# A change to a kernel

A Trainium2 kernel in raw Bass for eight cores. Each change is traced through the code before it is run; then its result is given, and at the end why.

## The reference

~~~python
import numpy as np
import jax
import jax.numpy as jnp
def _softmax(x, axis=-1):
    return jax.nn.softmax(x, axis=axis)
def _gelu(x):
    return jax.nn.gelu(x, approximate=True)
def _silu(x):
    return jax.nn.silu(x)
def _sigmoid(x):
    return jax.nn.sigmoid(x)
def _layernorm(x, axis=-1, eps=1e-05):
    m = jnp.mean(x, axis=axis, keepdims=True)
    v = jnp.var(x, axis=axis, keepdims=True)
    return (x - m) / jnp.sqrt(v + eps)
def _scatter_add(tgt, idx, src, axis=0):
    return tgt.at[idx].add(src)
def _segment_sum(src, seg, n):
    return jax.ops.segment_sum(src, seg, n)
kernel_name = 'mk_recurrent_d1_jaxref_r4_aa565d'
def setup_inputs(seed: int=0):
    np.random.seed(seed)
    _w = jnp.asarray
    def _L0_attn_setup():
        import jax, jax.numpy as jnp
        import numpy as np
        DIM = 512
        N_HEADS = 32
        N_KV_HEADS = 8
        HEAD_DIM = DIM // N_HEADS
        ROPE_BASE = 10000.0
        BATCH = 2
        SEQ = 512
        def _rope_cos_sin(seq_len, dtype=jnp.float32):
            inv_freq = 1.0 / ROPE_BASE ** (jnp.arange(0, HEAD_DIM, 2, dtype=jnp.float32) / HEAD_DIM)
            pos = jnp.arange(seq_len, dtype=jnp.float32)
            freqs = pos[:, None] * inv_freq[None, :]
            return (jnp.cos(freqs).astype(dtype), jnp.sin(freqs).astype(dtype))
        def _apply_rope(x, cos, sin):
            cos = cos[None, None, :, :]
            sin = sin[None, None, :, :]
            x_even = x[..., ::2]
            x_odd = x[..., 1::2]
            rot_even = x_even * cos - x_odd * sin
            rot_odd = x_even * sin + x_odd * cos
            out = jnp.stack((rot_even, rot_odd), axis=-1)
            return out.reshape(x.shape)
        key = jax.random.key(seed)
        ks = jax.random.split(key, 5)
        s = 0.02
        return {'x': jax.random.normal(ks[0], (BATCH, SEQ, DIM), dtype=jnp.float32), 'wq': jax.random.normal(ks[1], (DIM, N_HEADS * HEAD_DIM), dtype=jnp.float32) * s, 'wk': jax.random.normal(ks[2], (DIM, N_KV_HEADS * HEAD_DIM), dtype=jnp.float32) * s, 'wv': jax.random.normal(ks[3], (DIM, N_KV_HEADS * HEAD_DIM), dtype=jnp.float32) * s, 'wo': jax.random.normal(ks[4], (DIM, DIM), dtype=jnp.float32) * s}
    _L0_attn_in = _L0_attn_setup()
    def _L0_ffn_setup():
        import jax, jax.numpy as jnp
        import numpy as np
        key = jax.random.key(seed)
        k1, k2, k3, k4 = jax.random.split(key, 4)
        B, S, D_IN, D_OUT = (4, 1024, 512, 512)
        x = jax.random.normal(k1, (B, S, D_IN), dtype=jnp.float32)
        weight = jax.random.normal(k2, (D_OUT, D_IN), dtype=jnp.float32) * 0.02
        scale_weight = jax.random.uniform(k3, (D_OUT,), dtype=jnp.float32, minval=0.5, maxval=1.5)
        bias = jax.random.normal(k4, (D_OUT,), dtype=jnp.float32) * 0.02
        return {'x': x, 'weight': weight, 'scale_weight': scale_weight, 'bias': bias}
    _L0_ffn_in = _L0_ffn_setup()
    _d = {'L0_attn_x': _L0_attn_in['x'], 'L0_attn_wq': _L0_attn_in['wq'], 'L0_attn_wk': _L0_attn_in['wk'], 'L0_attn_wv': _L0_attn_in['wv'], 'L0_attn_wo': _L0_attn_in['wo'], 'L0_ffn_weight': _L0_ffn_in['weight'], 'L0_ffn_scale_weight': _L0_ffn_in['scale_weight'], 'L0_ffn_bias': _L0_ffn_in['bias']}
    _x0 = _d['L0_attn_x']
    _d['L0_attn_x'] = jax.random.normal(jax.random.fold_in(jax.random.key(seed), 1), (8, 1024, 512), dtype=_x0.dtype)
    del _x0
    return _d
def reference(L0_attn_x, L0_attn_wq, L0_attn_wk, L0_attn_wv, L0_attn_wo, L0_ffn_weight, L0_ffn_scale_weight, L0_ffn_bias):
    def _L0_attn_ref(x, wq, wk, wv, wo):
        import jax, jax.numpy as jnp
        import numpy as np
        DIM = 512
        N_HEADS = 32
        N_KV_HEADS = 8
        HEAD_DIM = DIM // N_HEADS
        ROPE_BASE = 10000.0
        BATCH = 2
        SEQ = 512
        def _rope_cos_sin(seq_len, dtype=jnp.float32):
            inv_freq = 1.0 / ROPE_BASE ** (jnp.arange(0, HEAD_DIM, 2, dtype=jnp.float32) / HEAD_DIM)
            pos = jnp.arange(seq_len, dtype=jnp.float32)
            freqs = pos[:, None] * inv_freq[None, :]
            return (jnp.cos(freqs).astype(dtype), jnp.sin(freqs).astype(dtype))
        def _apply_rope(x, cos, sin):
            cos = cos[None, None, :, :]
            sin = sin[None, None, :, :]
            x_even = x[..., ::2]
            x_odd = x[..., 1::2]
            rot_even = x_even * cos - x_odd * sin
            rot_odd = x_even * sin + x_odd * cos
            out = jnp.stack((rot_even, rot_odd), axis=-1)
            return out.reshape(x.shape)
        b, s, _ = x.shape
        q = (x @ wq).reshape(b, s, N_HEADS, HEAD_DIM).transpose(0, 2, 1, 3)
        k = (x @ wk).reshape(b, s, N_KV_HEADS, HEAD_DIM).transpose(0, 2, 1, 3)
        v = (x @ wv).reshape(b, s, N_KV_HEADS, HEAD_DIM).transpose(0, 2, 1, 3)
        cos, sin = _rope_cos_sin(s, x.dtype)
        q = _apply_rope(q, cos, sin)
        k = _apply_rope(k, cos, sin)
        rep = N_HEADS // N_KV_HEADS
        if rep > 1:
            k = jnp.repeat(k, rep, axis=1)
            v = jnp.repeat(v, rep, axis=1)
        scores = jnp.einsum('bhqd,bhkd->bhqk', q, k) / HEAD_DIM ** 0.5
        causal = jnp.tril(jnp.ones((s, s), dtype=bool))
        scores = jnp.where(causal[None, None], scores, -jnp.inf)
        probs = jax.nn.softmax(scores, axis=-1)
        out = jnp.einsum('bhqk,bhkd->bhqd', probs, v)
        out = out.transpose(0, 2, 1, 3).reshape(b, s, DIM)
        return out @ wo
    def _L0_ffn_ref(x, weight, scale_weight, bias):
        import jax, jax.numpy as jnp
        import numpy as np
        w = weight * scale_weight[:, None]
        out = jnp.einsum('bsi,oi->bso', x, w) + bias
        return out
    x = L0_attn_x
    xn = _layernorm(x, axis=-1)
    s = _L0_attn_ref(xn, L0_attn_wq, L0_attn_wk, L0_attn_wv, L0_attn_wo)
    g = _silu(_L0_ffn_ref(xn, L0_ffn_weight, L0_ffn_scale_weight, L0_ffn_bias))
    x = x + s * g
    return x
_drawn_inputs = setup_inputs
def setup_inputs(seed=0):
    import zlib
    import numpy as np
    out = dict(_drawn_inputs(seed))
    spreads = {}
    factors = {'L0_attn_wq': 8.0,
     'L0_attn_wk': 8.0,
     'L0_attn_wv': 8.0,
     'L0_attn_wo': 8.0,
     'L0_ffn_weight': 8.0,
     'L0_ffn_scale_weight': 8.0,
     'L0_ffn_bias': 64.0}
    for name, (base, spread) in spreads.items():
        noise = np.random.default_rng([zlib.crc32(name.encode()), seed]).standard_normal(out[name].shape)
        drawn = base * np.exp(spread * noise) if base else spread * noise
        out[name] = jnp.asarray(drawn.astype(out[name].dtype))
    for name, factor in factors.items():
        out[name] = (out[name] * factor).astype(out[name].dtype)
    return out
~~~

## The kernel

This version passes the check below. Parts that the changes do not touch are left out, as marked.

~~~python
from contextlib import ExitStack
import concourse.bass as bass
from concourse import mybir
F32 = mybir.dt.float32
BF16 = mybir.dt.bfloat16
ALU = mybir.AluOpType
ACT = mybir.ActivationFunctionType
AX = mybir.AxisListType
CORES, S, D = 8, 1024, 512
P = 128
BANK = 512
HD = 16
KV, R = 8, 4
NC = D // P
NT = S // P
HALF = S // 2
HT = NT // 2
EPS = 1e-5
LOWEST = -3.0e38
# ... lines 20 to 25 stand in the diff
LAG = 2
ST_BANKS, BANKS = 3, 4
KROWS = P // 2
QUADS = [(s, kt) for s in range(STEPS) for kt in range(HT * (s // KV + 1))]
FIRST = [min(z for z, q in enumerate(QUADS) if q[0] == s) for s in range(STEPS)] + [len(QUADS)]
NZ = len(QUADS)
DIAGONAL = {z: n for n, z in enumerate(z for z, (s, kt) in enumerate(QUADS) if kt >= HT * (s // KV))}
def columns(z):
# ... lines 34 to 48 stand in the diff
M_LATER = 2
MUL_SLOT = 1
BT_SLOT = 4
REL_ACT = 0.33
# ... lines 53 to 68 stand in the diff
_k = [("C", ("K", 0), c) for c in range(2 * NC)]
PROLOGUE = ([("T", 0), ("T", 1)] + _k[:K_A] + [("T", 2)] + _k[K_A:K_B] + [("T", 3)] + _k[K_B:]
            + projection([("E", 0, 0), ("O", 0, 0), ("E", 0, 1), ("O", 0, 1)])
            + [("WT", 0), ("WT", 1)] + projection([("V", 0)]) + [("WT", 2), ("WT", 3)] + projection([("F", 0)])
            + woven(projection([("F", 1), ("F", 2)])[:A0_CHUNKS], a_units(0))
            + projection([("F", 1), ("F", 2), ("F", 3)])[A0_CHUNKS:M0_AT] + [("M", 0)]
            + woven(projection([("F", 1), ("F", 2), ("F", 3)])[M0_AT:], a_units(1)[:EARLY_A]))
FILL = [[] for _ in range(NZ)]
def spread(ops, first, last):
    for i, o in enumerate(ops):
        FILL[first + i * (last - first) // len(ops)].append(o)
# ... lines 80 to 88 left out
for t in range(HT, NT):
    FILL[0].append(("T", t))
spread(projection([("K", 1), ("E", 1, 0), ("O", 1, 0)]), K1_FIRST, Q_DONE)
spread(projection([("E", 1, 1), ("O", 1, 1), ("V", 1)] + [("F", t) for t in range(HT, NT)]), Q_DONE, FIRST[KV])
# ... lines 93 to 96 left out
       + [("C", ("WP", t), c) for t in range(HT + 2, WHOLE) for c in range(NC - 1)]
       + [("C", ("WF", WHOLE), c) for c in range(TAIL_FROM)], WP_FIRST, NZ)
A_LAST = FIRST[STEPS - 2] + 1
A_RATE = [RATE0] * 2 + [1.0] * (A_LAST - 2)
# ... lines 101 to 107 stand in the diff
        _z += 1
    A_SLOTS[_z].append(_o)
    A_END[_o[1]] = _z
    _done += _c
A_START = {s: min(z for z in range(NZ) if ("A", s, 0) in A_SLOTS[z]) for s in range(2, STEPS)}
O_SLOT = [FIRST[s + 1] - 1 + LAG for s in range(STEPS)]
SMALL, M_SLOT = {}, {}
for s in range(1, STEPS):
    assert A_END[s] + 3 <= FIRST[s], s
    M_SLOT[s] = A_END[s] + (M_LATER if A_END[s] + M_LATER + 3 <= FIRST[s] else 1)
    SMALL.setdefault(M_SLOT[s], []).append(("M", s))
# ... lines 119 to 125 stand in the diff
            done += took(o)
    placed += [(M_AT, o) for o in SMALL.get(z, [])]
    return [o for _, o in sorted(placed, key=lambda e: e[0])]
GROUPS = [(0, 2, NZ - 3), (2, HT, NZ - 1)]
GROUP_OF = {t: g for g, (a, b, _) in enumerate(GROUPS) for t in range(a, b)}
# ... lines 131 to 135 left out
A_READY = {piece: n for n, piece in enumerate([("BT", p) for p in range(KV - 1)]
                                              + [("BT", KV - 1, g) for g in range(len(GROUPS))])}
SLOTS = [slot_ops(z) for z in range(NZ)]
ORDER = PROLOGUE + [o for ops in SLOTS for o in ops] + TAIL
SA_AT = {o: n for n, o in enumerate(o for o in ORDER if o[0] in ("T", "WT", "A", "M") and o not in ACT_T)}
# ... lines 141 to 148 left out
def place_banks():
    now, vector, release = 0, 0, {}
    free, holds = [0] * (BANKS + ST_BANKS), [None] * (BANKS + ST_BANKS)
    cost = {"C": 850, "PV": 900, "ST": 200, "T": 250, "WT": 250, "M": 60}
    for z, ops in [(-1, PROLOGUE)] + list(enumerate(SLOTS)) + [(NZ, TAIL)]:
        inside = 0 <= z < NZ
        if z == FIRST[STEPS - 1] + LAG:
            b = min(range(BANKS), key=lambda i: free[i])
            BANK_OF["last sums"], BEFORE["last sums"], free[b] = b, holds[b], 2e9
# ... lines 158 to 164 stand in the diff
            if piece not in BANK_OF:
                b = min(range(BANKS + (ST_BANKS if o[:2] == ("A", 0) else 0)), key=lambda i: free[i])
                now = max(now, min(free[b], now + 600))
                BANK_OF[piece], BEFORE[piece], holds[b] = b, holds[b], piece
            b = BANK_OF[piece]
            if o[0] == "C":
                free[b] = 1e9 if inside or o[2] < LAST_CHUNK[piece] else now + 3500
                if inside and o[2] == LAST_CHUNK[piece]:
                    after = len(SLOTS[z + 1]) if z + 1 < NZ else 1
# ... lines 174 to 180 stand in the diff
ACT_SIDE, DVE_SIDE, POOL_SIDE, SP_SIDE = ({z: [] for z in range(NZ + 6)} for _ in range(4))
TILE_JOBS = {0: (("K", 0),), 3: (("K", 1),)}
for hf in range(2):
    for i in range(2):
# ... lines 185 to 187 left out
for m in (3, 4, 5):
    for job in TILE_JOBS[m]:
        ACT_SIDE[JOB_END[job] + 1].append(("EVAC", job))
# ... lines 191 to 213 left out
for kind, tiles in (("W", range(HT)), ("WP", range(HT, WHOLE))):
    for t in tiles:
        z = JOB_END[kind, t]
        DVE_SIDE[z + 1].append((kind, t))
        POOL_SIDE[z + 1].append((kind, t))
        if kind == "W":
            SP_SIDE[z + 3].append(("OUT", t))
for s in range(1, STEPS):
    DVE_SIDE[A_END[s]] += [("S", s, step) for step in range(4 + s // KV)]
    SP_SIDE[M_SLOT[s]].insert(0, ("MLOAD", s))
    if s >= QBUF:
        z = max(FIRST[s - QBUF + 1], STORE_SLOT[4 + (s % KV) // 4] + 1 if s >= KV else 0)
        assert z + 2 <= A_START[s]
# ... lines 227 to 233 stand in the diff
        def psum(name, shape):
            return ctx.enter_context(nc.psum_tensor(name, shape, F32))
        def sem(name):
            return ctx.enter_context(nc.semaphore(name))
        q_parts = nc.dram_tensor("q_parts", [2, 2, 3, 2, P, HALF], BF16, kind="Internal").ap()
        k_parts = nc.dram_tensor("k_parts", [2, 3, 2, KROWS, HALF], BF16, kind="Internal").ap()
        st = psum("st", [P, ST_BANKS, BANK])
        pp = psum("pp", [P, BANKS, BANK])
        o_ps = psum("o_ps", [P, BANK])
        q_stack = sb("q_stack", [P, QBUF, R * HALF], BF16)
        k_stack = sb("k_stack", [P, 2, KV, HALF], BF16)
        probs = sb("probs", [P, PBUF, R, BANK])
        w_qk = sb("w_qk", [P, NC, 5, P])
        w_v = sb("w_v", [P, NC, P])
        w_o = sb("w_o", [P, NC, D])
        w_f = sb("w_f", [P, NC, D])
# ... lines 250 to 256 stand in the diff
        x_t = sb("x_t", [P, NT, D])
        xn = sb("xn", [P, 2, D])
        stats = sb("stats", [P, NT, 6])
        mean_var = sb("mean_var", [P, NT, 2])
        rstd = sb("rstd", [P, NT])
        xn_T = sb("xn_T", [P, NC, HALF])
        ev = sb("ev", [P, 2, 2, HALF])
        turn = sb("turn", [P, 2, 2, HALF])
        parts = sb("parts", [P, 2, 3, 2, HALF], BF16)
        v_ones = sb("v_ones", [P, NT, KV, 2 * HD])
        mp = sb("mp", [P, 2, R, 8])
        m_rest = sb("m_rest", [P, R, HT])
        m_parts = sb("m_parts", [P, 3, R, HT], BF16)
        m_rows = sb("m_rows", [P, P], BF16)
        o_sb = sb("o_sb", [P, 2, HALF])
        r_sum = sb("r_sum", [P, HALF // 32])
        a_pair = sb("a_pair", [P, 2, HALF])
        a_T = sb("a_T", [P, NC, HALF])
        y_f = sb("y_f", [P, 2, D])
        gate = sb("gate", [P, NT, D])
# ... lines 277 to 279 left out
        raw_k = probs[:, 2, 0, :].rearrange("p (c n) -> p c n", c=NC)
        x_loaded = [sem(f"x_loaded{t}") for t in range(NT)]
        wk_loaded, wq_loaded, wv_loaded = sem("wk_loaded"), sem("wq_loaded"), sem("wv_loaded")
# ... lines 283 to 288 stand in the diff
        rstd_done = sem("rstd_done")
        normed = sem("normed")
        pj_full = sem("pj_full")
        act_read = sem("act_read")
        dve_read = sem("dve_read")
        turned = sem("turned")
        turned_copied = sem("turned_copied")
        roped = [sem(f"roped{m}") for m in range(6)]
        part_copied = [sem(f"part_copied{m}") for m in range(6)]
        split = [sem(f"split{m}") for m in range(6)]
        stored = [[sem(f"stored{m}_{c}") for c in range(3 if m in IN_PARTS else 1)] for m in range(6)]
        k_loaded = [sem(f"k_loaded{hf}") for hf in range(2)]
        q_loaded = [sem(f"q_loaded{i}") for i in range(QBUF)]
        m_loaded = [sem(f"m_loaded{i}") for i in range(QBUF)]
        sa_full = sem("sa_full")
        sa_free = sem("sa_free")
        m_step = sem("m_step")
        st_full = sem("st_full")
        exp_done = sem("exp_done")
        masked = sem("masked")
        pv_done = sem("pv_done")
        o_copied = sem("o_copied")
        o_turned = sem("o_turned")
        divided, last_divided = sem("divided"), sem("last_divided")
        a_ready = sem("a_ready")
        r_done = sem("r_done")
        y_done = sem("y_done")
        tanh_done = sem("tanh_done")
        first_gates, gate_done = sem("first_gates"), sem("gate_done")
        added, finished = sem("added"), sem("finished")
        out_stored = sem("out_stored")
        block = ctx.enter_context(nc.Block())
        def wait_read(eng, piece):
            if piece in SA_AT:
                eng.wait_ge(sa_free, SA_AT[piece] + 1)
            elif piece in TURNED:
                eng.wait_ge(turned_copied, TURNED[piece] + 1)
            elif piece in ACT_JOBS:
                eng.wait_ge(act_read, ACT_JOBS.index(piece) + 1)
            else:
                eng.wait_ge(dve_read, DVE_JOBS.index(piece) + 1)
        def bank_of(piece):
            b = BANK_OF[piece]
            return pp[:, b, :] if b < BANKS else st[:, b - BANKS, :]
# ... lines 333 to 336 left out
        def columns_of(op):
            first, last = GROUPS[op[2]][:2] if len(op) > 2 else (0, HT)
# ... lines 339 to 341 left out
        def divide_step(eng, queue, op, done):
# ... lines 343 to 348 left out
            queue.tensor_tensor(blocks(a_pair[:, pair % 2, :], cols)[:, :, side * HD:(side + 1) * HD],
                                blocks(o_t[:, n % 2, :], cols)[:, :, 0:HD],
                                r_sum[:, b, None].to_broadcast([P, b.stop - b.start, HD]), ALU.mult).then_inc(done, 1)
        def wait_turned(eng, piece):
            if piece in TURNED:
                eng.wait_ge(turned, TURNED[piece] + 1)
            else:
                eng.wait_ge(sa_full, SA_AT[piece] + 1)
# ... lines 357 to 362 left out
        def rope_step(eng, queue, m, step, mine):
# ... lines 364 to 376 left out
            else:
# ... lines 378 to 381 left out
                queue.tensor_tensor(ev[rows, b, 1, :], turn[rows, mine, 0, :], turn[rows, mine, 1, :],
                                    ALU.add).then_inc(roped[m], 1)
# ... lines 384 to 390 left out
        def _(sp):
            def side(name):
                kind, n = name[0], name[1]
                if kind == "STORE":
# ... lines 395 to 398 left out
                    if c.stop == 3:
                        sp.wait_ge(split[n], 2)
                    else:
                        sp.wait_ge(part_copied[n], c.stop)
                    sp.dma_start(dst[c].rearrange("c e p t -> p (c e) t"),
                                 parts[rows, n % 2, c].rearrange("p c e t -> p (c e) t")).then_inc(stored[n][c.start], 16)
                elif kind == "KLOAD":
                    src = k_parts[n].rearrange("c e (i h) t -> c (e i) (h t)", i=8)
                    first_row = (0, 3 * HD, 5 * HD)
                    for c in ((2, 1, 0) if len(name) == 2 else name[2]):
                        for done in stored[3 * n][:3 - c]:
                            sp.wait_ge(done, 16)
                        rows = slice(first_row[c], first_row[c] + HD * (3 - c))
                        sp.dma_start(k_stack[rows, n].rearrange("r h t -> r (h t)"),
                                     src[0:3 - c].rearrange("c r t -> r c t")).then_inc(k_loaded[n], 16)
                elif kind == "QLOAD":
                    hf, g = divmod(n, KV)
                    if n >= QBUF:
# ... lines 417 to 422 stand in the diff
                        rows = slice(first_row[c], first_row[c] + HD * (3 - c))
                        sp.dma_start(q_stack[rows, n % QBUF, :],
                                     src[c][:, None, :].to_broadcast([HD, 3 - c, R * HALF])).then_inc(
                                         q_loaded[n % QBUF], 16)
                elif kind == "MLOAD":
                    sp.wait_ge(sa_free, SA_AT["M", n] + 1)
                    for c in range(3):
# ... lines 430 to 435 stand in the diff
                    elif n in POOL_FINAL:
                        sp.wait_ge(added, WHOLE + 1 + POOL_FINAL.index(n))
                    else:
                        sp.wait_ge(finished, [t for t in range(HT, NT) if t not in POOL_FINAL].index(n) + 1)
                    sp.dma_start(out[n * P:(n + 1) * P, :], x_t[:, n, :]).then_inc(out_stored, 16)
            for t in range(2):
                sp.dma_start(x_t[:, t, :], x[t * P:(t + 1) * P, :]).then_inc(x_loaded[t], 16)
            sp.dma_start(raw_k, wk.rearrange("(c p) n -> p c n", p=P)).then_inc(wk_loaded, 16)
            for t in range(2, HT):
                sp.dma_start(x_t[:, t, :], x[t * P:(t + 1) * P, :]).then_inc(x_loaded[t], 16)
            sp.dma_start(raw_q, wq.rearrange("(c p) n -> p c n", p=P)).then_inc(wq_loaded, 16)
            sp.dma_start(cos_sin[0:KROWS, 1, :, :], rope_k[0]).then_inc(table_loaded[1], 16)
            sp.dma_start(cos_sin[:, 0, :, :], rope_q[0]).then_inc(table_loaded[0], 16)
            for t in range(HT, NT):
                sp.dma_start(x_t[:, t, :], x[t * P:(t + 1) * P, :]).then_inc(x_loaded[t], 16)
            with nc.allow_non_contiguous_dma(reason="512 scales, once"):
                sp.dma_start(scale_c[:, :], wscale.rearrange("(c p) -> p c", p=P)).then_inc(wf_loaded, 16)
            sp.dma_start(raw_f, wf.rearrange("(c p) n -> p c n", p=P)).then_inc(wf_loaded, 16)
            sp.dma_start(w_v[:, :, :], wv.rearrange("(c p) n -> p c n", p=P)).then_inc(wv_loaded, 16)
            sp.dma_start(bias_bc[:, :], wbias.rearrange("(a n) -> a n", a=1).to_broadcast([P, D])).then_inc(
                bias_loaded, 16)
            wo_rows = wo.rearrange("(c s h d) n -> s h d c n", c=NC, s=2, h=R)
# ... lines 458 to 467 stand in the diff
            sp.wait_ge(roped[1], 5)
            sp.wait_ge(roped[2], 5)
            sp.dma_start(cos_sin[:, 0, :, :], rope_q[1]).then_inc(table_loaded[0], 16)
# ... lines 471 to 475 left out
            sp.wait_ge(out_stored, 16 * NT)
        @block.tensor
        def _(pe):
            def strips(to, stationary, moving, start, stop):
                for j in range(0, P, 32):
                    mm = nc.tensor.matmul(to[j:j + 32, :], stationary[:, j:j + 32], moving, start=start, stop=stop)
                return mm
            def chunk(job, c):
# ... lines 484 to 498 left out
                if kind == "F":
                    pe.wait_ge(sa_free, SA_AT["WT", c] + 1)
                    mm = strips(pp[:, bank, :], xn_T[:, c, k % HT * P:(k % HT + 1) * P], w_f[:, c, :], start, stop)
                elif kind == "V":
                    if start:
                        pe.wait_ge(wv_loaded, 16)
                    for i in range(NC):
                        mm = strips(pp[:, bank, c * P:(c + 1) * P], xn_T[:, i, c * P:(c + 1) * P], w_v[:, i, :],
                                    i == 0, i == NC - 1)
                elif kind in "KEO":
# ... lines 509 to 511 left out
                    mm = strips(pp[:, bank, tokens], w_qk[:, c % NC, tile, :], xn_T[:, c % NC, tokens], start, stop)
                else:
                    pe.wait_ge(a_ready, 1 + A_READY[{"W": ("BT", c), "WP": ("BT", KV // 2 + c),
                                                     "WF": ("BT", KV // 2 + c) if c < NC - 1 else
                                                           ("BT", KV - 1, GROUP_OF[k % HT])}[kind]])
                    pe.wait_ge(wo_loaded, 16 * 2 * R)
                    mm = strips(pp[:, bank, :], a_T[:, c, k % HT * P:(k % HT + 1) * P], w_o[:, c, :], start, stop)
                if c == LAST_CHUNK[job]:
                    mm.then_inc(pj_full, 1)
            def small(op):
                kind, n = op[0], op[1]
                bank = BANK_OF[op]
                if BEFORE[op]:
# ... lines 525 to 538 stand in the diff
                    for j in range(0, 3 * R * HT, 32):
                        rows = slice(j, min(j + 32, 3 * R * HT))
                        mm = nc.tensor.matmul(pp[rows, bank, 0:P], turned_parts[:, rows], ident16[:, :],
                                              start=True, stop=True)
                    mm.then_inc(sa_full, 1)
                elif kind == "T":
                    pe.wait_ge(normed, n + 1)
                    for c in range(NC):
                        mm = nc.tensor.transpose(pp[:, bank, c * P:(c + 1) * P], xn[:, n % 2, c * P:(c + 1) * P],
                                                 ident[:, :])
                    mm.then_inc(turned if op in TURNED else sa_full, 1)
                else:
                    pe.wait_ge(wf_scaled, NC)
                    for c in range(NC):
                        mm = nc.tensor.transpose(pp[:, bank, c * P:(c + 1) * P], raw_f[:, c, n * P:(n + 1) * P],
                                                 ident[:, :])
                    mm.then_inc(sa_full, 1)
            def scores(z, h):
                s, kt = QUADS[z]
                first, n = columns(z)
                unit = R * z + h
                if z == FIRST[s] and h == 0:
                    pe.wait_ge(m_loaded[s % QBUF], 48 * (s // QBUF + 1))
                if unit >= ST_BANKS:
                    pe.wait_ge(exp_done, unit - ST_BANKS + 1)
                strips(st[:, unit % ST_BANKS, 0:n],
                       k_stack[0:ROWS, kt // HT, s % KV, kt % HT * P:(kt % HT + 1) * P],
                       q_stack[0:ROWS, s % QBUF, h * HALF + first:h * HALF + first + n], True, True).then_inc(st_full, 1)
            def weigh(z):
                s, kt = QUADS[z]
                first, n = columns(z)
                if z == FIRST[s]:
                    wait_read(pe, ("V", s // KV))
# ... lines 572 to 575 left out
                else:
                    pe.wait_ge(exp_done, R * (z + 1))
                if s == STEPS - 1:
                    if z == FIRST[s]:
                        wait_read(pe, BEFORE["last sums"])
                    for g, (a, b, last) in enumerate(GROUPS):
                        a, b = max(a * P, first), b * P
                        if a >= b:
                            continue
                        for h in range(R):
                            mm = nc.tensor.matmul(sums_of(g)[32 * h:32 * h + 32, a:b], v_ones[:, kt, s % KV, :],
                                                  probs[:, z % PBUF, h, a - first:b - first], start=(kt == 0),
                                                  stop=(z == last))
                else:
                    for h in range(R):
                        mm = nc.tensor.matmul(o_ps[32 * h:32 * h + 32, first:first + n], v_ones[:, kt, s % KV, :],
                                              probs[:, z % PBUF, h, 0:n], start=(kt == 0),
                                              stop=(z + 1 == FIRST[s + 1]))
                mm.then_inc(pv_done, 1)
            pe.wait_ge(consts, 4)
# ... lines 596 to 603 stand in the diff
                    weigh(op[1])
                elif op[0] == "C":
                    chunk(op[1], op[2])
                else:
                    small(op)
        @block.vector
        def _(dve):
            def taken(op):
                kind, n = op[0], op[1]
# ... lines 613 to 627 stand in the diff
                    dve.wait_ge(sa_full, before + 1)
                    nc.vector.tensor_copy(m_rows[0:3 * R * HT, :],
                                          got[0:3 * R * HT, 0:P]).then_inc(sa_free, 1)
                elif kind == "T":
                    dve.wait_ge(sa_full, before + 1)
                    nc.vector.tensor_copy(xn_T[:, :, n % HT * P:(n % HT + 1) * P],
                                          got.rearrange("p (c t) -> p c t", c=NC)).then_inc(sa_free, 1)
                else:
                    dve.wait_ge(sa_full, before + 1)
                    nc.vector.tensor_copy(w_f[:, n, :], got).then_inc(sa_free, 1)
            def side(name):
                kind, n = name[0], name[1]
                if kind == "LN":
# ... lines 641 to 643 left out
                    if len(name) == 2 or name[2] == 1:
# ... lines 645 to 647 left out
                        nc.vector.tensor_scalar(mean_var[:, n, 1:2], mean_var[:, n, 1:2], EPS, None,
                                                ALU.add).then_inc(ln_step, 1)
# ... lines 650 to 676 left out
                elif kind == "BT":
# ... lines 678 to 685 left out
                    nc.vector.transpose(a_T[:, n % (KV // 2), cols], a_pair[:, n % 2, cols]).then_inc(a_ready, 1)
                elif kind == "Y":
# ... lines 688 to 693 left out
                    nc.vector.tensor_tensor(y_f[:, n % 2, :], pp[:, bank, :], bias_bc[:, :],
                                            ALU.add).then_inc(dve_read, 1)
                elif kind == "G":
                    dve.wait_ge(tanh_done, n + 1)
                    nc.vector.scalar_tensor_tensor(out=gate[:, n, :], in0=gate[:, n, :], scalar=1.0,
                                                   in1=y_f[:, n % 2, :], op0=ALU.add, op1=ALU.mult).then_inc(gate_done, 1)
                else:
                    bank = BANK_OF[kind, n]
                    to = y_f[:, n % 2, :] if kind == "WP" else gate[:, n, :]
# ... lines 703 to 708 left out
            def split_maxima(s, step):
                m = mp[:, s % 2, :, 0:HT]
                last = SA_AT["A", s, len(UNITS[s]) - 1]
                if step == 0:
                    dve.wait_ge(sa_free, last + 1)
                    if s >= KV:
                        nc.vector.tensor_tensor(m, m, mp[:, s % 2, :, HT:2 * HT], ALU.max).then_inc(m_step, 1)
# ... lines 716 to 756 left out
                         + [("LN", 5), ("SPLIT", 1, 0), ("LN", 6), ("SPLIT", 1, 1)]):
                side(name)
            run([("WT", 0), ("WT", 1)], [])
            side(("LN", 7))
# ... lines 761 to 767 stand in the diff
                side(("S", 0, i))
            run([("M", 0)] + a_units(1)[:EARLY_A], [("Y", 2)])
            side(("Y", 3))
            left = []
            for z in range(NZ):
                first = [("NORM", 6), ("NORM", 7)] if z == 0 else []
                left = run(SLOTS[z], sorted(first + left + DVE_SIDE[z], key=lambda n: n[0] not in ("Y", "W", "WP")), True)
            for name in DVE_SIDE[NZ]:
                side(name)
            for g in range(len(GROUPS)):
                side(("DT", STEPS - 1, g))
                side(("R", STEPS - 1, g))
                divide_step(dve, nc.vector, ("MUL", STEPS - 1, g), last_divided)
                side(("BT", KV - 1, g))
            for t in range(HT, NT):
                side(("WF", t))
                if t not in POOL_FINAL:
# ... lines 785 to 787 left out
                    nc.vector.tensor_tensor(x_t[:, t, :], x_t[:, t, :], gate[:, t, :], ALU.add).then_inc(finished, 1)
        @block.scalar
        def _(act):
# ... lines 791 to 805 left out
            def side(name):
                kind, n = name[0], name[1]
                if kind == "EVAC":
                    job = n
# ... lines 810 to 816 stand in the diff
                                           act_read, 1)
                        return
                    m = 3 * job[1] if job[0] == "K" else 3 * job[1] + 1 + job[2]
# ... lines 820 to 867 left out
            for z in range(NZ):
                _, n = columns(z)
# ... lines 870 to 885 left out
        def _(pool):
# ... lines 887 to 890 left out
            def side(name):
# ... lines 892 to 898 left out
                elif kind == "G":
# ... lines 900 to 903 left out
                    nc.gpsimd.tensor_tensor(gate[:, n, :], gate[:, n, :], y_f[:, n % 2, :],
                                            ALU.add).then_inc(first_gates, 1)
                else:
# ... lines 907 to 910 left out
                    nc.gpsimd.tensor_tensor(x_t[:, n, :], x_t[:, n, :], part, ALU.add).then_inc(added, 1)
            nc.gpsimd.memset(minus_half[:, :], -0.5).then_inc(consts, 1)
            pool.wait_ge(consts, 1)
            nc.gpsimd.memset(ident[:, :], 0.0).then_inc(consts, 1)
            pool.wait_ge(consts, 2)
            nc.gpsimd.affine_select(out=ident[:, :], in_=ident[:, :], compare_op=ALU.not_equal, fill=1.0, base=0,
                                    pattern=[[-1, P]], channel_multiplier=1).then_inc(consts, 1)
            pool.wait_ge(consts, 3)
            nc.gpsimd.tensor_copy(ident16[:, :], ident[:, :]).then_inc(consts, 1)
# ... lines 920 to 934 stand in the diff
            for i in range(3):
                side(("ROPE", 2, i))
            for t in (6, 7):
# ... lines 938 to 942 left out
            for z in range(NZ):
                if z in DIAGONAL:
                    pool.wait_ge(exp_done, R * (z + 1))
                    nc.gpsimd.affine_select(out=probs[:, z % PBUF, :, 0:P], in_=probs[:, z % PBUF, :, 0:P],
                                            pattern=[[0, R], [1, P]], compare_op=ALU.is_ge, fill=0.0,
                                            base=0, channel_multiplier=-1).then_inc(masked, 1)
                for name in POOL_SIDE[z]:
# ... lines 950 to 955 stand in the diff
    import numpy as np
    inv = (1.0 / 10000.0 ** (np.arange(0, HD, 2, dtype=np.float32).astype(np.float64) / HD)).astype(np.float32)
    freqs = np.arange(S, dtype=np.float32)[None, :] * inv[:, None]
    both = np.stack([np.cos(freqs.astype(np.float64)), np.sin(freqs.astype(np.float64))], 1).astype(np.float32)
    both = np.repeat(both, copies, axis=0)
    return np.ascontiguousarray(np.stack([both[:, :, :HALF], both[:, :, HALF:]]))
def kernel(**inputs):
    import numpy as np
    import concourse.bacc as bacc
    from concourse.bass_utils import run_bass_kernel_spmd
    nc = bacc.Bacc("TRN2", target_bir_lowering=False, num_devices=1)
    x = np.ascontiguousarray(inputs["L0_attn_x"])
    args = [nc.dram_tensor("x", (S, D), F32, kind="ExternalInput").ap()]
# ... lines 969 to 974 stand in the diff
    build(nc, *args)
    maps = [dict(shared, x=np.ascontiguousarray(x[c])) for c in range(CORES)]
    r = run_bass_kernel_spmd(nc, maps, core_ids=list(range(CORES)))
    return np.stack([r.results[c]["out"] for c in range(CORES)])
~~~

## The check

Each version is built for the chip and then run in the instruction-level simulator with its race detector on. The run must end, and the outputs must be finite and agree with the reference within bounds. A version can fail by a data race, a semaphore race, a deadlock, NaN or inf, wrong values, a read of memory that it has not written, or a refusal by the build. The simulator fills memory that was never written with NaN and refuses most reads of bytes that still belong to an earlier tile. The race detector takes semaphore waits and drains, with what follows from them, as order. Queue order serves between TensorE's matmuls and transposes, except in the row-tile case below; on another engine it does not order a compute instruction's write after an earlier compute instruction's read, whatever the distance. It also counts as data races, when nothing orders them, two engines on one PSUM bank and 32-partition quadrant, reads included; two matmuls from different row tiles of one tiling mode into one bank and quadrant; and two Pool instructions in which different Q7 cores both read or both write the same 16 partitions, the cores being counted from each operand's start partition. A wait on an engine's compute instruction covers its earlier compute instructions. Most reads of SBUF or PSUM bytes last written under another tensor's name are refused, padding included.

## Change 1, to the kernel above

~~~diff
--- before.py
+++ after.py
@@ -20,6 +20,8 @@
 MASKED = -1.0e30
 DATA_ROWS = 96
 ROWS = 99
+EDGE_KEYS = (5,) * 12 + (4,) * 17
+EDGE_STEP, EDGE_LOW, EDGE_HIGH = 55, -93, 72
 STEPS = 2 * KV
 QBUF = 6
 PBUF = 3
@@ -34,15 +36,20 @@
     s, kt = QUADS[z]
     first = max(kt * P - s // KV * HALF, 0)
     return first, HALF - first
+def woven(a, b):
+    at = [((i + 0.5) / len(a), 0, o) for i, o in enumerate(a)] + [((i + 0.5) / len(b), 1, o) for i, o in enumerate(b)]
+    return [o for _, _, o in sorted(at, key=lambda e: e[:2])]
 def units(s):
     out = []
     for t in (0, 3, 1, 2):
-        for h in range(R):
-            if s >= KV:
-                out += [(h, t, 0, BANK, False), (h, t, BANK, (t + 1) * P, True)]
-            else:
-                out.append((h, t, 0, (t + 1) * P, True))
+        wide = (t + 1) * P
+        heads = BANK // wide
+        edges = [(h, heads, t, s // KV * HALF, wide, True) for h in range(0, R, heads)]
+        below = [(h, 1, t, 0, BANK, False) for h in range(R)] if s >= KV else []
+        out += woven(below, edges) if below else edges
     return out
+def columns_of_piece(piece):
+    return piece[1] * piece[4]
 UNITS = [units(s) for s in range(STEPS)]
 RATE0 = 0.85
 M_AT = 0.5
@@ -53,16 +60,13 @@
 REL_DVE = 0.9
 def projection(jobs):
     return [("C", job, c) for job in jobs for c in range(NC)]
-def woven(a, b):
-    at = [((i + 0.5) / len(a), 0, o) for i, o in enumerate(a)] + [((i + 0.5) / len(b), 1, o) for i, o in enumerate(b)]
-    return [o for _, _, o in sorted(at, key=lambda e: e[:2])]
 def a_units(s):
     return [("A", s, i) for i in range(len(UNITS[s]))]
 WARM = 30
 K_A = 1
 K_B = 2
-Y1_AT = 11
-EARLY_A = 8
+Y1_AT = 7
+EARLY_A = 6
 DVE_T = (2, 3)
 ACT_T = [("T", t) for t in range(NT) if t not in DVE_T]
 A0_CHUNKS, M0_AT = 6, 8
@@ -101,7 +105,7 @@
 A_SLOTS = [[] for _ in range(NZ)]
 A_END = {0: -1}
 _all = [o for s in range(1, STEPS) for o in a_units(s)][EARLY_A:]
-_cost = [UNITS[s][i][3] + 64 for _, s, i in _all]
+_cost = [columns_of_piece(UNITS[s][i]) + 64 for _, s, i in _all]
 _done, _z = 0, 0
 for _o, _c in zip(_all, _cost):
     while (_done + _c / 2) / sum(_cost) > sum(A_RATE[:_z + 1]) / sum(A_RATE):
@@ -119,7 +123,7 @@
 def slot_ops(z):
     long = FILL[z][:1] + ([("PV", z - LAG)] if z >= LAG else []) + FILL[z][1:]
     placed = [(h / R - 0.01, ("ST", z, h)) for h in range(R)]
-    for ops, took in ((long, lambda o: 1), (A_SLOTS[z], lambda o: UNITS[o[1]][o[2]][3] + 64)):
+    for ops, took in ((long, lambda o: 1), (A_SLOTS[z], lambda o: columns_of_piece(UNITS[o[1]][o[2]]) + 64)):
         total, done = sum(took(o) for o in ops), 0
         for o in ops:
             placed.append(((done + took(o) / 2) / total, o))
@@ -158,7 +162,7 @@
         for i, o in enumerate(ops):
             for b in release.get((z, i), []):
                 free[b] = now
-            now += UNITS[o[1]][o[2]][3] / 2.4 if o[0] == "A" else cost[o[0]]
+            now += columns_of_piece(UNITS[o[1]][o[2]]) / 2.4 if o[0] == "A" else cost[o[0]]
             if o[0] in ("ST", "PV"):
                 continue
             piece = o[1] if o[0] == "C" else o
@@ -174,7 +178,7 @@
                     at = int((REL_DVE if piece in DVE_JOBS else REL_ACT) * after)
                     release.setdefault((z + 1, at), []).append(b)
             else:
-                vector = max(vector, now) + (UNITS[o[1]][o[2]][3] if o[0] == "A" else 700)
+                vector = max(vector, now) + (columns_of_piece(UNITS[o[1]][o[2]]) if o[0] == "A" else 700)
                 free[b] = vector + 200
 place_banks()
 JOB_END = {o[1]: z for z, ops in enumerate(SLOTS) for o in ops if o[0] == "C"}
@@ -227,7 +231,7 @@
         SP_SIDE[z].append(("QLOAD", s))
 SPLITS = {s: 4 + s // KV for s in range(STEPS)}
 SPLIT_BASE = {s: sum(SPLITS[j] for j in range(s)) for s in range(STEPS)}
-def build(nc, x, wq, wk, wv, wo, wf, wscale, wbias, rope_q, rope_k, out):
+def build(nc, x, wq, wk, wv, wo, wf, wscale, wbias, rope_q, rope_k, edge_q, edge_k, out):
     with ExitStack() as ctx:
         def sb(name, shape, dt=F32):
             return ctx.enter_context(nc.sbuf_tensor(name, shape, dt))
@@ -250,7 +254,6 @@
         scale_c = sb("scale_c", [P, NC])
         bias_bc = sb("bias_bc", [P, D])
         cos_sin = sb("cos_sin", [P, 2, 2, HALF])
-        mask = sb("mask", [P, BANK])
         ident = sb("ident", [P, P])
         ident16 = sb("ident16", [P, P], BF16)
         minus_half = sb("minus_half", [P, 1])
@@ -283,6 +286,9 @@
         wf_loaded, wo_loaded, bias_loaded = sem("wf_loaded"), sem("wo_loaded"), sem("bias_loaded")
         table_loaded = [sem("table_q_loaded"), sem("table_k_loaded")]
         consts = sem("consts")
+        k_edge_loaded = [sem(f"k_edge_loaded{i}") for i in range(2)]
+        q_edge_loaded = [sem(f"q_edge_loaded{i}") for i in range(QBUF)]
+        q_cleared = [sem(f"q_cleared{i}") for i in range(QBUF)]
         w_placed = sem("w_placed")
         wf_scaled = sem("wf_scaled")
         ln_step = sem("ln_step")
@@ -417,6 +423,10 @@
                         sp.wait_ge(st_full, 4 * FIRST[n - QBUF + 1])
                     src = q_parts[hf, g // 4].rearrange("c e (i h) t -> c (e i) (h t)", i=8)[
                         :, :, g % 4 * R * HALF:(g % 4 + 1) * R * HALF]
+                    if n >= QBUF:
+                        sp.dma_start(q_stack[DATA_ROWS:ROWS, n % QBUF, :].rearrange("a (n b) -> a n b", b=BANK),
+                                     edge_q[0:ROWS - DATA_ROWS, None, :].to_broadcast(
+                                         [ROWS - DATA_ROWS, R, BANK])).then_inc(q_cleared[n % QBUF], 16)
                     m, first_row = 3 * hf + 1 + g // 4, (0, 3 * HD, 5 * HD)
                     for c in (range(3) if len(name) == 2 else name[2]):
                         sp.wait_ge(stored[m][c if m in IN_PARTS else 0], 16)
@@ -430,6 +440,16 @@
                         sp.dma_start(
                             q_stack[DATA_ROWS + c:DATA_ROWS + c + 1, n % QBUF, :].rearrange("a (n q) -> a n q", q=P),
                             m_rows[R * HT * c:R * HT * (c + 1), :]).then_inc(m_loaded[n % QBUF], 16)
+                elif kind == "KEDGE":
+                    heads = slice(0, 1) if n == 0 else slice(1, 2 * KV)
+                    count = heads.stop - heads.start
+                    sp.dma_start(k_stack[DATA_ROWS:P].rearrange("a n g t -> a (n g) t")[:, heads, :],
+                                 edge_k[:, None, :].to_broadcast([P - DATA_ROWS, count, HALF])).then_inc(
+                                     k_edge_loaded[n], 16)
+                elif kind == "QEDGE":
+                    sp.dma_start(q_stack[DATA_ROWS:P, n, :].rearrange("a (n b) -> a n b", b=BANK),
+                                 edge_q[:, None, :].to_broadcast([P - DATA_ROWS, R, BANK])).then_inc(
+                                     q_edge_loaded[n], 16)
                 elif kind == "OUT":
                     if n < HT:
                         sp.wait_ge(added, n + 1)
@@ -458,10 +478,12 @@
             for s in range(2):
                 for h in range(R):
                     sp.dma_start(w_o[(2 * h + s) * HD:(2 * h + s + 1) * HD, :, :], wo_rows[s, h]).then_inc(wo_loaded, 16)
-            for name in ([("STORE", 0, 0), ("STORE", 0, 1), ("KLOAD", 0, (2, 1)), ("STORE", 0, 2), ("STORE", 1, 0),
-                          ("KLOAD", 0, (0,)), ("STORE", 1, 1), ("QLOAD", 0, (0,)), ("STORE", 1, 2), ("QLOAD", 0, (1, 2))]
+            for name in ([("KEDGE", 0), ("QEDGE", 0), ("STORE", 0, 0), ("STORE", 0, 1), ("KLOAD", 0, (2, 1)), ("STORE", 0, 2), ("STORE", 1, 0),
+                          ("KLOAD", 0, (0,)), ("STORE", 1, 1), ("QLOAD", 0, (0,)), ("STORE", 1, 2), ("QLOAD", 0, (1, 2)),
+                          ("KEDGE", 1), ("QEDGE", 1)]
                          + [("QLOAD", s) for s in range(1, 4)]
-                         + [("MLOAD", 0), ("STORE", 2), ("QLOAD", 4), ("QLOAD", 5)]):
+                         + [("MLOAD", 0), ("QEDGE", 2), ("QEDGE", 3), ("STORE", 2), ("QEDGE", 4), ("QEDGE", 5),
+                            ("QLOAD", 4), ("QLOAD", 5)]):
                 side(name)
             sp.wait_ge(roped[0], 5)
             sp.dma_start(cos_sin[0:KROWS, 1, :, :], rope_k[1]).then_inc(table_loaded[1], 16)
@@ -525,14 +547,26 @@
                     wait_read(pe, BEFORE[op])
                 if kind == "A":
                     hf, g = divmod(n, KV)
-                    h, t, first, width, _ = UNITS[n][op[2]]
+                    h0, heads, t, first, width, edge = UNITS[n][op[2]]
                     if op[2] == 0:
                         for i in range(hf + 1):
                             pe.wait_ge(k_loaded[i], 48)
+                        pe.wait_ge(k_edge_loaded[0 if n == 0 else 1], 16)
                         pe.wait_ge(q_loaded[n % QBUF], 48 * (n // QBUF + 1))
-                    strips(bank_of(op)[:, 0:width],
-                           q_stack[0:DATA_ROWS, n % QBUF, h * HALF + t * P:h * HALF + (t + 1) * P],
-                           k_stack[0:DATA_ROWS, first // HALF, g, 0:width], True, True).then_inc(sa_full, 1)
+                        pe.wait_ge(q_edge_loaded[n % QBUF], 16)
+                        if n >= QBUF:
+                            pe.wait_ge(q_cleared[n % QBUF], 16 * (n // QBUF))
+                    for i in range(heads):
+                        to = bank_of(op)[:, i * width:(i + 1) * width]
+                        mine = slice((h0 + i) * HALF + t * P, (h0 + i) * HALF + (t + 1) * P)
+                        below = width - P if edge else width
+                        if below:
+                            mm = strips(to[:, 0:below], q_stack[0:DATA_ROWS, n % QBUF, mine],
+                                        k_stack[0:DATA_ROWS, first // HALF, g, 0:below], True, True)
+                        if edge:
+                            mm = strips(to[:, below:width], q_stack[:, n % QBUF, mine],
+                                        k_stack[:, first // HALF, g, below:width], True, True)
+                    mm.then_inc(sa_full, 1)
                 elif kind == "M":
                     pe.wait_ge(m_step, SPLIT_BASE[n] + SPLITS[n])
                     turned_parts = m_parts.rearrange("p c h t -> p (c h t)")
@@ -596,8 +630,6 @@
             for op in ORDER:
                 for _ in range(WARM if op == ("T", 0) else 0):
                     nc.tensor.matmul(o_ps[:, 0:P], ident16[:, :], ident16[:, :], start=True, stop=True)
-                if op == ("ST", 0, 0):
-                    pe.wait_ge(consts, 8)
                 if op[0] == "ST":
                     scores(op[1], op[2])
                 elif op[0] == "PV":
@@ -613,15 +645,12 @@
                 before = SA_AT[op]
                 got = bank_of(op)
                 if kind == "A":
-                    h, t, _, width, edge = UNITS[n][op[2]]
+                    h, heads, t, _, width, edge = UNITS[n][op[2]]
                     dve.wait_ge(sa_full, before + 1)
-                    if edge:
-                        nc.vector.tensor_tensor_reduce(got[:, 0:width], got[:, 0:width], mask[:, BANK - width:BANK],
-                                                       1.0, LOWEST, ALU.add, ALU.max,
-                                                       mp[:, n % 2, h, t:t + 1]).then_inc(sa_free, 1)
-                    else:
-                        nc.vector.tensor_reduce(mp[:, n % 2, h, HT + t:HT + t + 1], got[:, 0:width], AX.X,
-                                                ALU.max).then_inc(sa_free, 1)
+                    column = t if edge else HT + t
+                    nc.vector.tensor_reduce(mp[:, n % 2, h:h + heads, column],
+                                            got[:, 0:heads * width].rearrange("p (h k) -> p h k", h=heads), AX.X,
+                                            ALU.max).then_inc(sa_free, 1)
                 elif kind == "M":
                     if n:
                         dve.wait_ge(m_loaded[(n - 1) % QBUF], 48 * ((n - 1) // QBUF + 1))
@@ -761,7 +790,6 @@
             run([("WT", 2), ("WT", 3)], [])
             for name in [("NORM", 4), ("NORM", 5)]:
                 side(name)
-            dve.wait_ge(consts, 8)
             run(a_units(0)[:Y1_AT], [("Y", 0)])
             run(a_units(0)[Y1_AT:], [("Y", 1)])
             for i in range(SPLITS[0]):
@@ -810,7 +838,7 @@
                     bank = BANK_OF[job]
                     if job[0] == "V":
                         if job[1] == 0:
-                            act.wait_ge(consts, 8)
+                            act.wait_ge(consts, 5)
                         wait_made(act, job)
                         nc.scalar.copy(v_ones[:, HT * job[1]:HT * (job[1] + 1), :, 0:HD],
                                        pp[:, bank, :].rearrange("p (t k d) -> p t k d", t=HT, k=KV)).then_inc(
@@ -920,15 +948,8 @@
             for t in range(HT):
                 power(t)
             pool.wait_ge(consts, 4)
-            nc.gpsimd.memset(mask[:, :], 0.0).then_inc(consts, 1)
+            nc.gpsimd.memset(v_ones[:, :, :, :].rearrange("p t k d -> p (t k d)"), 1.0).then_inc(consts, 1)
             pool.wait_ge(consts, 5)
-            nc.gpsimd.affine_select(out=mask[:, BANK - P:BANK], in_=mask[:, BANK - P:BANK], compare_op=ALU.is_ge,
-                                    fill=MASKED, base=0, pattern=[[-1, P]], channel_multiplier=1).then_inc(consts, 1)
-            pool.wait_ge(consts, 6)
-            nc.gpsimd.memset(v_ones[:, :, :, :].rearrange("p t k d -> p (t k d)"), 1.0).then_inc(consts, 1)
-            pool.wait_ge(consts, 7)
-            nc.gpsimd.memset(k_stack[DATA_ROWS:P, :, :, :], 1.0).then_inc(consts, 1)
-            pool.wait_ge(consts, 8)
             power(4)
             side(("SPLIT", 0, 1))
             power(5)
@@ -950,6 +971,18 @@
                     side(name)
             for name in POOL_SIDE[NZ] + [("WF", t) for t in POOL_FINAL]:
                 side(name)
+def edge_tables():
+    import numpy as np
+    keys = np.arange(P)
+    last = np.cumsum(EDGE_KEYS)
+    q, k = np.zeros((P - DATA_ROWS, P), np.float32), np.zeros((P - DATA_ROWS, P), np.float32)
+    k[:ROWS - DATA_ROWS] = 1.0
+    for row, (n, end) in enumerate(zip(EDGE_KEYS, last), ROWS - DATA_ROWS):
+        first = end - n
+        k[row, first:end] = np.exp2(EDGE_LOW + EDGE_STEP * np.arange(n, dtype=np.float32))
+        before = np.minimum(keys - first, n - 1)
+        q[row] = np.where(before < n - 1, -np.exp2(EDGE_HIGH - EDGE_STEP * np.maximum(before, -1).astype(np.float32)), 0)
+    return [np.ascontiguousarray(np.tile(a, (1, BANK // P)).astype(mybir.dt.np(mybir.dt.bfloat16))) for a in (q, k)]
 _WEIGHTS = ["L0_attn_wq", "L0_attn_wk", "L0_attn_wv", "L0_attn_wo", "L0_ffn_weight", "L0_ffn_scale_weight",
             "L0_ffn_bias"]
 def rope_table(copies):
@@ -969,6 +1002,7 @@
     shared = {name: np.ascontiguousarray(inputs[name]) for name in _WEIGHTS}
     shared["rope_q"] = rope_table(P // (HD // 2))
     shared["rope_k"] = rope_table(KV)
+    shared["edge_q"], shared["edge_k"] = edge_tables()
     for name, a in shared.items():
         args.append(nc.dram_tensor(name, a.shape, mybir.dt.from_np(a.dtype), kind="ExternalInput").ap())
     args.append(nc.dram_tensor("out", (S, D), F32, kind="ExternalOutput").ap())
~~~

### Trace

1. Hunks in order.
 - Constants: `EDGE_KEYS` (12 fives, 17 fours), step 55, low -93, high 72.
 - `woven` moves up. `units` now yields six-field tuples with several heads per piece; `columns_of_piece` is added.
 - `Y1_AT` 11→7 and `EARLY_A` 8→6. The cost sums in the A slots, `slot_ops` and `place_banks` change.
 - `build` gains `edge_q` and `edge_k`. The `mask` tile goes, and 14 semaphores come.
 - QLOAD gains a clear of rows 96..98. New DMA kinds KEDGE and QEDGE are placed in the SP list.
 - PE `A` has up to four heads per bank, and the edge block contracts 128 rows.
 - DVE `A` becomes one `tensor_reduce`.
 - `consts` stops at 5, and the waits for 8 go. Pool loses the mask and `k_stack` memsets.
 - `edge_tables` and two inputs are added.

2. Units. BANK // wide gives 4 heads for t=0, 2 for t=1, and 1 each for t=2 and t=3. A step below 8 has 1+4+2+4 = 11 pieces; a later step has 27. Widths times heads are 512, 512, 384 and 512 columns, so each piece fits one 2 KiB bank. `piece[1] * piece[4]` is heads times width, as the tuple order says. Both unpackings take six fields. `woven` is defined before `UNITS` is built.

3. Is each piece computed fully? For t=1, h0=2, i=1: `to` is columns 256..511, below=128, q columns start at 3*512+128, and the last 128 keys go to columns 128..255 of `to`. For t=0, below=0, so only the edge matmul runs and `mm` is set. For s=9 the edge has first=512, hf index 1, while the below pieces have first=0, index 0, width 512 and edge False. Each matmul has start=True on its own columns. The Trainium skill's page on PSUM says that clears bits and not data, so earlier blocks in the bank survive; nothing accumulates. Every output column is written.

4. Do contractions of 96 and 128 rows form different row tiles? Both start at row 0 and are taller than 64 rows. `scores` uses 99 rows from row 0 in the same manner. No second row-tile origin appears.

5. Reduce. For h=0, heads=4, width=128, `got[:, 0:512]` seen as [P,4,128] reduces to [P,4], and `mp[:, n % 2, 0:4, 0]` is [P,4]. Below pieces write column HT+t. Step 0 of `split_maxima` takes the max with columns HT..2HT only if s >= KV, exactly when they are written. Every column 0..3 of each head is covered once. One PSUM input is legal on VectorE.

6. Edge arithmetic. Sum of `EDGE_KEYS` is 60+68=128 over 29 rows, filling 99..127. For a group of 5, k is 2^-93, 2^-38, 2^17, 2^72, 2^127, all finite in bf16. For b = query - first, q is -2^(72-55b) for b=0..3, zero from b=4, and -2^127 for earlier queries. The product with key j is -2^(-21+55(j-b)): -2^-21 at j=b (harmless), -2^34 at j=b+1 (masked). A key's column is nonzero in its own row only, and past groups have q=0. The mask is causal. Edge blocks start on multiples of 128 keys and queries, matching the 128-periodic tables.

7. Does anything overflow? At j=b+3 the product is -2^144, so PSUM holds -inf. No infinite operand exists, so 0*inf cannot form. All overflowing terms are negative, so inf-inf cannot form either. The max drops -inf because the diagonal key is always finite. Would the check object to an intermediate -inf? The printed kernel already applies exp to diagonal scores before `affine_select` zeroes them. With weights scaled by 8, q and k have standard deviation about 3.6 and scores after /4 about 13. Across this many early rows, a future key exceeding the row maximum by 88 is likely, and exp then gives inf in `probs`. That makes tolerance of a discarded infinity plausible, though not certain.

8. Who writes k rows 96..127? KEDGE 0 writes (n g)=0, and KEDGE 1 writes 1..15. A(0) reads hf 0, g 0 after `k_edge_loaded[0]`; later steps wait on `[1]`. Step 8's scores at kt<4 read (0,0), covered by the earlier wait. KLOAD ends at row 96 (80+16), so the ranges are disjoint. Shapes agree: [32,count,512] on both sides.

9. q rows 96..127. QEDGE n writes slot n with rows 96..98 zero, all before A(n), which waits for `q_edge_loaded`. MLOAD n then writes the shift rows after `sa_free` of M(n), which follows every A(n) on PE. For n=6 the clear follows `st_full` >= 4*FIRST[1], i.e. every score of step 0, which itself waited for `m_loaded`. A(6) waits q_cleared 16. For n=12, A waits 32, and the second increment is issued only after step 6's scores, so no wait can be met by a foreign increment. Rows 99..127 are constant after QEDGE. The last reuse, n=15, slot 3, waits 32: clears of 9 and 15. QEDGE and the data loads of QLOAD in one slot touch disjoint rows.

10. Can SP and PE lock? KEDGE 0 and QEDGE 0 lead the list with no wait. KEDGE 1 and QEDGE 1 precede MLOAD 0, the entry that waits for M(0). A(1) therefore gets its tables. QEDGE 2..5 follow MLOAD 0, but A(2) onwards is in the slots after M(0). STORE 2 lies between, as before, ahead of the q loads that need it; its Rope waits do not depend on A(2). No cycle is seen.

11. Removed const waits. The v_ones memset is now increment 5, and ACT waits 5 before copying V. `weigh` at FIRST[s] waits for V's read, so PE sees the ones columns through ACT. PE's wait for 8 guarded k ones, replaced by `k_edge_loaded`. DVE's guarded `mask`, now absent. Pool keeps `wait_ge(consts, 5)` after the memset.

12. Schedule asserts. A work totals 7*5824-3456+8*15040=157632 over a rate sum of 80.7. A(1)'s last midpoint is (2368-224)/157632*80.7=1.10, slot 1, and 1+3<=4. A(2): about 4.1, slot 4, 7<=8. A(8): about 26.7, well under 29. A(9): about 34.4, slot 34, under 37. A(15): slot 80, 83<=88. QLOAD 6 is at 4 against a start near 13. QLOAD 8 depends on `STORE_SLOT[4]`, whose line is left out; A_START[8] moves from about 20 to 19.

13. Bank order. A piece in the prologue may follow F0 in a bank, which DVE frees in Y 0 among the first 7 A(0) pieces. `place_banks` frees F0 only 3500 later, and prefers the bank that is free earliest. Five other banks recycle through A pieces meanwhile, so F0's bank is chosen late, roughly past piece 7. The body of `run` is left out, so this stays approximate. mp slot reuse: M(1) is in slot 2 and A(3) starts in slot 4, so DVE has passed the earlier splits through PE's `m_step` wait.

14. Host side. `shared` gains edge_q then edge_k, matching the parameter order; both are [32,512] bf16. exp2 at -148 is discarded by `where`. SBUF shrinks by 2 KiB, and with 14 more semaphores the kernel stays below the 256 on the core, of which some are reserved.

15. Weighing. No fault is found. The riskiest new access is the edge matmul's read of `q_stack[96:99]` on a reused slot, closed by `pe.wait_ge(q_cleared[n % QBUF], 16 * (n // QBUF))`. Remaining risks are the discarded -inf of step 7, then the bank order of step 13 and the assert of step 12. A pass is the forecast.

Verdict before the run: it passes the check (chance of passing: 75 in 100).

### Result

The version produced NaN or inf.

~~~text
NonfiniteError: st has 16684 nonfinite elements, 25.457763671875%
~~~

## Trying a fix

The message counts 16684 nonfinite values in a 128 by 512 bank of `st`. Step 7 saw the -inf but supposed it tolerated. In one 128 by 128 edge block a group of five starting at key f overflows at 3f + 3 places, a group of four at 2f + 1: a later key's product is at least 2^144 in magnitude. The twelve fives give 1026 and the seventeen fours 3145, together 4171; four heads give 16684, the t=0 piece of step 0. The line `EDGE_STEP, EDGE_LOW, EDGE_HIGH = 55, -93, 72` sets this off. A repair needs finite products at distances 1 to 5 that still dwarf the scores, and a negligible one at distance 0. Changing the three exponents keeps all 29 rows; smaller groups would need more rows than are left.

~~~diff
--- before.py
+++ after.py
@@ -22,5 +22,5 @@
 ROWS = 99
 EDGE_KEYS = (5,) * 12 + (4,) * 17
-EDGE_STEP, EDGE_LOW, EDGE_HIGH = 55, -93, 72
+EDGE_STEP, EDGE_LOW, EDGE_HIGH = 28, -56, 42
 STEPS = 2 * KV
 QBUF = 6
~~~

The product at distance d becomes -2^(-14 + 28d): -2^-14 on the diagonal, -2^14 at the next key, and at most 2^126 in magnitude at distance 5, so every entry stays finite. Scores before the division by 4 have a deviation near 52, far below 16384, and the maximum only shifts the softmax, so small errors cancel. Shapes, waits and order do not change. The bank order of step 13 and a hidden race remain the risks, with a pass likely. Chance of passing: 82 in 100.

The patched version passed the check.

The run confirms that bounded exponents pass; it was not made on a chip. This cures the overflow and keeps the change's packed edge matmuls and waits. It gives up mask strength: the weakest masked products, at the next key inside a group and at the first key of a group for every earlier query, are -2^14 instead of -2^34. The forecast's "The product at distance d" therefore holds only for queries no earlier than the one just before the key's group; all earlier ones share that query's value. The forecast's "-2^-14 on the diagonal" fails for each group's last key, whose product is 0. Its "the maximum only shifts the softmax" rests on left-out exp lines.

## Why change 1 failed

The check requires finite values here of what the maximum reads from `st`, even where the maximum discards them; the first run's refusal shows it.

Before the change, 96 data rows made the edge scores, and VectorE added the finite `MASKED = -1.0e30` from `mask` afterwards. No product of two large table entries was formed in PSUM.

On a chip, IEEE arithmetic would give -inf, which the maximum drops; not run.

The trace in hindsight. Step 7 went wrong. It found "-2^144, so PSUM holds -inf" and then let it pass because "The max drops -inf", although the stated check lists NaN or inf as a failure. Its support was an analogy, "exp then gives inf in `probs`". That was an estimate of data, never shown, about an exp whose instruction is not printed, so it could not establish tolerance.

Step 7 also tested only j=b+3. Step 6 had already given earlier queries -2^127, yet never multiplied that by the key values. Earlier queries against j=2 and the keys after it supply 4118 of the overflowing elements in a block, the other 53 coming from queries inside a group. Adding the exponents `EDGE_HIGH` plus one step and `EDGE_LOW` plus two steps would have shown the overflow for every earlier query. Step 15 then demoted this certain event to a remaining risk under "No fault is found". The patched version keeps the tables' layout and bounds that product.

To carry over. When a mask is built from products of powers of two in a matmul, multiply, in each contracted row, the stationary value of largest magnitude by every moving value and require a finite fp32 product and a finite sum over the rows, even for elements that a later maximum drops. An assumed infinity elsewhere in the kernel does not show that the check tolerates one.
